# A change to a kernel

A Trainium2 kernel in raw Bass. Each change is traced through the code before it is run; then its result is given, and at the end why.

## The inputs

From the reference program:

~~~python
kernel_name = 'mk_xattn_seq_d1_seqx_r2_51e4e8'
~~~

The reference program's inputs, by name, type and shape:

~~~text
x: float32 [4, 2048, 640]
ctx_768: float32 [4, 154, 384]
L0_xattn_Wq: float32 [640, 640]
L0_xattn_Wk: float32 [384, 640]
L0_xattn_Wv: float32 [384, 640]
L0_xattn_Wq_ca: float32 [4, 640]
L0_xattn_Wk_ca: float32 [384, 640]
L0_xattn_Wv_ca: float32 [384, 640]
L0_xattn_Wout: float32 [640, 640]
L0_xattn_b_out: float32 [640]
~~~

## The kernel

This version passes the check below. Parts that the changes do not touch are left out, as marked.

~~~python
from contextlib import ExitStack
import numpy as np
import concourse.bass as bass
from concourse import mybir
F32 = mybir.dt.float32
F32R = mybir.dt.float32r
ACT = mybir.ActivationFunctionType
ALU = mybir.AluOpType
AX_X = mybir.AxisListType.X
B, S, HID = 4, 2048, 640
HEADS, DH = 8, 80
CAD, TOK, CTX = 384, 4, 154
KEYS = CTX - TOK
SCALE = float(DH) ** -0.5
P = 128
KT = HID // P
CT = CAD // P
CHUNK = 512
CHUNKS = S // CHUNK
ST = CHUNK // P
NST = S // P
VW = DH + 1
REM = KEYS - P
GRP = 4
HT = HEADS * TOK
HALF = HID // 2
BH = B * HT
ROW_OF = np.linspace(0, CAD - 1, S).astype(np.int64)
WIN0 = [int(ROW_OF[CHUNK * i]) for i in range(CHUNKS)]
WIN = max(int(ROW_OF[CHUNK * i + CHUNK - 1]) - WIN0[i] + 1 for i in range(CHUNKS))
TILE_HEADS = [[h for h in range(HEADS) if h * DH < (j + 1) * P and (h + 1) * DH > j * P] for j in range(KT)]
PAIRS = [(j, h) for j in range(KT) for h in TILE_HEADS[j]]
PAIR_AT = {jh: n for n, jh in enumerate(PAIRS)}
BANK_HEADS = [[0, 1, 2], [3, 4, 5], [6, 7]]
def score_runs():
    runs = []
    for bank, heads in enumerate(BANK_HEADS):
        for j in range(KT):
            own = [h for h in TILE_HEADS[j] if h in heads]
            if own:
                runs.append((bank, j, own[0], len(own)))
    return runs
RUNS = score_runs()
SLOTS = S // P
def turns():
    order = [("x", 0, kt) for kt in range(KT)] + [("q", 0, j) for j in range(KT)]
    for s in range(SLOTS):
        c, t = divmod(s, ST)
        ahead = c + 1 < CHUNKS
        if t == ST - 1 and ahead:
            order += [("q", c + 1, j) for j in range(KT)]
        order += [("p", s, part) for part in range(3)]
        if ahead:
            order += [("x", c + 1, kt) for kt in X_EARLY[t] + X_LATE[t]]
            if t == GATHER_AT:
                order.append(("gather", c + 1))
        if s == 0:
            order.append(("gather", 0))
        order += [("o", s, 0), ("o", s, 1)]
    used, copied, use, bank = [0, 0], [0, 0], {}, 1
    for name in order:
        bank = name[2] if name[0] == "o" else 1 - bank
        use[name] = (bank, used[bank], copied[bank])
        used[bank] += 1
        copied[bank] += name[0] != "o"
    return use, used, copied
X_EARLY = [[], [0], [2], []]
X_LATE = [[], [1], [3, 4], []]
GATHER_AT = 1
T_USE, T_USED, T_COPIED = turns()
T_HIGH = {}
for _use in T_USE:
    if _use[0] in "xq":
        T_HIGH[_use] = len(T_HIGH)
T_HIGHS = len(T_HIGH)
START = 1
GX = CHUNKS * KT
RUNG = 16
DIFF = TOK - 1
YW = HEADS * DIFF
SW = YW + 1
GYW = YW + TOK
PHASES, GROUPS = 2, 4
UNITS = CHUNKS * CT * GROUPS
M_BANKS = 3
T_BANK = 2
E_BUFS = 3
E_W = GROUPS * CAD
# ... lines 89 to 106 left out
class Steps:
    def __init__(self, eng, sem, rounds, per_round):
        self.eng, self.sem, self.base, self.per_round, self.n = eng, sem, rounds * per_round, per_round, 0
    def done(self, instruction):
        instruction.then_inc(self.sem, 1)
        self.n += 1
        self.eng.wait_ge(self.sem, self.base + self.n)
    def close(self):
        assert self.n == self.per_round, (self.n, self.per_round)
def cross_attention(nc, x, ctx, Wq, Wk, Wv, Wq_ca, Wk_ca, Wv_ca, Wout, b_out,
                    c_ident, c_head_of, c_block_of, c_pick, c_rem_of, c_last_row, c_hi_lo, c_spread, out):
    with ExitStack() as stack:
        def sb(name, shape, dt=F32):
            return stack.enter_context(nc.sbuf_tensor(name, shape, dt))
        def sem(name):
            return stack.enter_context(nc.semaphore(name))
# ... lines 123 to 128 left out
        vw2_b = sb("vw2_b", [3 * HT + 2, HID], F32R)
        vw2_all = nc.dram_tensor("vw2_all", (3, B * HT, HID), F32, kind="Internal").ap()
        gyw_b = sb("gyw_b", [P, len(PAIRS), GYW])
        gyw_all = nc.dram_tensor("gyw_all", (B, P, len(PAIRS) * GYW), F32, kind="Internal").ap()
        xc = sb("xc", [P, 2 * ST, HID])
        xt_h, xt_l = sb("xt_h", [P, KT, CHUNK], F32R), sb("xt_l", [P, KT, CHUNK], F32R)
        y_all = sb("y_all", [P, NST, HEADS, SW + 7])
        y_flat = y_all[:, :, :, :].rearrange("p s h n -> p (s h n)")
        wk = y_flat[:, 0:CT * HID].rearrange("p (k n) -> p k n", k=CT)
        wv = y_flat[:, CT * HID:2 * CT * HID].rearrange("p (k n) -> p k n", k=CT)
        ca_rows4 = sb("ca_rows4", [TOK, CAD])
        ctx_in = sb("ctx_in", [P, 2, CAD])
        ca_hl = sb("ca_hl", [P, 2, CT, TOK])
        cst = sb("cst", [P, CT, PHASES, P])
        ca_mat = sb("ca_mat", [P, PHASES, CAD], F32R)
# ... lines 144 to 166 left out
        work = sb("work", [P, E_BUFS * E_W])
# ... lines 168 to 179 left out
        xt = work[:, 0:KT * CHUNK].rearrange("p (k s) -> p k s", k=KT)
# ... lines 181 to 199 left out
        ps_t = stack.enter_context(nc.psum_tensor("ps_t", [P, 2, 512], F32))
        ps_s = stack.enter_context(nc.psum_tensor("ps_s", [P, 3, 512], F32))
        ps_w = stack.enter_context(nc.psum_tensor("ps_w", [P, 3, 512], F32))
# ... lines 203 to 214 left out
            sem("kv_in"), sem("enc_full"), sem("enc_ready"), sem("kv_full"), sem("keys_ready"),
            sem("vals_ready"), sem("v_rem_in"))
        keys_high = sem("keys_high")
        y_ones = sem("y_ones")
        xc_in = [sem("xc_in0"), sem("xc_in1")]
        cst_base, ca_base_full, ca_base_ready = sem("cst_base"), sem("ca_base_full"), sem("ca_base_ready")
        gx_turned, xt_copied, gx_used, y_copied, g_split, gt_full, g_ready = (
            sem("gx_turned"), sem("xt_copied"), sem("gx_used"), sem("y_copied"), sem("g_split"), sem("gt_full"),
            sem("g_ready"))
        max_full, max_free, cst_max, ca_full, ca_ready = (
            sem("max_full"), sem("max_free"), sem("cst_max"), sem("ca_full"), sem("ca_ready"))
        sc_full, w_ready, w_used, sums_full, ssum_ready, z_full, z_done = (
            sem("sc_full"), sem("w_ready"), sem("w_used"), sem("sums_full"), sem("ssum_ready"), sem("z_full"),
# ... lines 228 to 231 left out
        t_full, t_free = [sem("t_full0"), sem("t_full1")], [sem("t_free0"), sem("t_free1")]
# ... lines 233 to 239 left out
        SETUP_LOADS = 12
        KV_LOADS = 6
        block = stack.enter_context(nc.Block())
        def bank_of(use):
            return T_USE[use][0]
        def filled(b, use):
            return b * T_USED[T_USE[use][0]] + T_USE[use][1] + 1
        def before(b, use):
            return START + b * T_COPIED[T_USE[use][0]] + T_USE[use][2]
        def copied(b, use):
            return before(b, use) + 1
        gx_banks = [ps_t[:, 0, :], ps_t[:, 1, :]]
# ... lines 252 to 254 left out
        def gy(bank):
            return ps_w[:, bank, 0:2 * HEADS * GYW].rearrange("p (t h n) -> p t h n", t=2, h=HEADS)
        def unit(u):
            phase, v = divmod(u, UNITS)
            q, v = divmod(v, CT * GROUPS)
            ct, r = divmod(v, GROUPS)
            return phase, q, ct, r, ps_s[:, u % M_BANKS, :]
        @block.sync
        def _(sp):
            sp.dma_start(ident[:, :], c_ident).then_inc(su_wq_in, 16)
            sp.dma_start(stage_w, Wq.rearrange("(k p) n -> p k n", p=P)).then_inc(su_wq_in, 16)
            sp.dma_start(wk, Wk_ca.rearrange("(k p) n -> p k n", p=P)).then_inc(su_in, 16)
            sp.dma_start(wv, Wv_ca.rearrange("(k p) n -> p k n", p=P)).then_inc(su_in, 16)
            sp.wait_ge(kv2_ready, 1)
            sp.dma_start(stage_w, Wout.rearrange("(k p) n -> p k n", p=P)).then_inc(su_wout_in, 16)
            sp.wait_ge(gyw_out, 16)
            with sp.Fori(0, B) as b:
                sp.wait_ge(s2_ready, START + b)
                sp.dma_start(gyw_b[:, :, :].rearrange("p n k -> p (n k)"),
                             gyw_all[bass.ds(b, 1)].rearrange("a p n -> p (a n)")).then_inc(kv_in, 16)
                sp.dma_start(wk, Wk.rearrange("(k p) n -> p k n", p=P)).then_inc(kv_in, 16)
                sp.dma_start(wv, Wv.rearrange("(k p) n -> p k n", p=P)).then_inc(kv_in, 16)
                sp.dma_start(ctx_in[:, 0, :], ctx[bass.ds(b, 1), 0:P, :].rearrange("a p n -> p (a n)")).then_inc(kv_in, 16)
                sp.dma_start(ctx_in[0:REM, 1, :],
                             ctx[bass.ds(b, 1), P:KEYS, :].rearrange("a p n -> p (a n)")).then_inc(kv_in, 16)
                sp.dma_start(ca_rows4[:, :],
                             ctx[bass.ds(b, 1), KEYS:CTX, :].rearrange("a p n -> p (a n)")).then_inc(kv_in, 16)
                def load_x(i, k):
                    sp.dma_start(xc[:, k * ST:(k + 1) * ST, :],
                                 x_rows[bass.ds(b * CHUNKS + i, 1)].rearrange("a p t n -> p (a t) n")).then_inc(xc_in[k], 16)
                sp.wait_ge(y_ready, START + b * NST)
                sp.wait_ge(wo_ready, 1)
                load_x(0, 0)
                load_x(1, 1)
                for i in range(2, CHUNKS):
                    sp.wait_ge(gx_turned, b * GX + (i - 1) * KT)
                    load_x(i, i % 2)
                sp.wait_ge(vw2_out, 16 * 3)
                for r in range(3):
                    sp.dma_start(vw2_b[r * HT:(r + 1) * HT, :].bitcast(F32), vw2_all[r, bass.ds(b * HT, HT), :]).then_inc(vw2_in, 16)
                sp.wait_ge(vals_ready, b + 1)
                for q in range(GRP):
                    sp.dma_start(v_rem[q * REM:(q + 1) * REM, :, q, 0:DH],
                                 v_tail[:, :].rearrange("p (r q d) -> p r q d", r=2, q=GRP)[:, :, q, :]).then_inc(v_rem_in, 16)
                for i in range(2):
                    sp.wait_ge(gx_turned, b * GX + (i + 3) * KT)
                    load_x(i, i)
                for c in range(CHUNKS):
                    if c:
                        sp.wait_ge(t_full[bank_of(("gather", c - 1))], filled(b, ("gather", c - 1)))
                    sp.dma_start(pick[:, :], c_pick[c]).then_inc(pick_in, 16)
                    if 1 <= c < CHUNKS - 1:
                        sp.wait_ge(y_ready, START + b * SLOTS + c * ST)
                        load_x(c + 1, (c + 1) % 2)
        @block.tensor
        def _(pe):
            def mm(out, lhs, rhs, start, stop):
                return nc.tensor.matmul(out, lhs, rhs, start=start, stop=stop, skip_group_check=True)
            def mm3(out, lhs_h, lhs_l, rhs_h, rhs_l, start, stop):
                mm(out, lhs_h, rhs_h, start, False)
                mm(out, lhs_h, rhs_l, False, False)
                return mm(out, lhs_l, rhs_h, False, stop)
            def turned(out, in_):
                k = in_.shape[0]
                return nc.tensor.transpose(out, in_, ident[0:k, 0:k])
            pe.wait_ge(su_wq_in, 16 * 2)
            def turn_wq(dst, j):
                for k in range(KT):
                    last = turned(dst[:, k * P:(k + 1) * P], stage_w[:, k, j * P:(j + 1) * P])
                return last
# ... lines 325 to 356 left out
            def turn_x(k, kt, bank, full):
                for t in range(ST):
                    last = turned(bank[:, t * P:(t + 1) * P], xc[:, k * ST + t, kt * P:(kt + 1) * P])
                last.then_inc(full, 1)
            with pe.Fori(0, B) as b:
# ... lines 362 to 383 left out
                def turn_base(a):
                    for c in range(CT):
                        last = turned(ps_w[:, a, c * P:(c + 1) * P], cst[:, c, a, :])
                    last.then_inc(ca_base_full, 1)
                def products(i, kt):
                    pe.wait_ge(xt_copied, b * GX + i * KT + kt + 1)
                    if kt == 0 and i == 0:
                        pe.wait_ge(ca_base_ready, PHASES * (b + 1))
                    if kt == 0 and i:
                        pe.wait_ge(y_copied, (b * CHUNKS + i) * 2)
                    h0, hs, n0 = TILE_HEADS[kt][0], len(TILE_HEADS[kt]), PAIR_AT[(kt, TILE_HEADS[kt][0])]
                    for t in range(ST):
                        at = t % 2 * HEADS * GYW + h0 * GYW
                        last = mm(ps_w[:, t // 2, at:at + hs * GYW], xt[:, kt, t * P:(t + 1) * P],
                                  gyw_b[:, n0:n0 + hs, :].rearrange("p n k -> p (n k)"), kt == 0 and t % 2 == 0, kt == KT - 1)
                    last.then_inc(gx_used, 1)
                def turn_g(i):
                    pe.wait_ge(g_split, (b * CHUNKS + i + 1) * 2)
                    if i:
                        pe.wait_ge(g_ready, b * CHUNKS + i)
                    for t in range(ST):
                        last = turned(ps_w[:, 2, t * P:(t + 1) * P], gst[:, t, :, :].rearrange("p h k -> p (h k)"))
                    last.then_inc(gt_full, 1)
                def max_unit(u):
# ... lines 408 to 411 left out
                        pe.wait_ge(keys_ready, b + 1)
                    if phase == 0 and ct == 0 and r == 0:
                        pe.wait_ge(g_ready, b * CHUNKS + q + 1)
                    if phase and u % M_BANKS == T_BANK and u < UNITS + M_BANKS:
                        pe.wait_ge(ca_ready, b * PHASES + 1)
                    rows = slice(32 * r, 32 * r + RUNG * phase + 3 * TOK)
                    mm(bank, ca_mat[rows, phase, ct * P:(ct + 1) * P], g[rows, q * CHUNK:(q + 1) * CHUNK], True,
                       True).then_inc(max_full, 1)
                def max_units(first, n):
                    for u in range(first, first + n):
                        max_unit(u)
                per_chunk = CT * GROUPS
                for m in range(GX + 1):
                    if m < GX:
                        i, kt = divmod(m, KT)
                        if kt == 0:
                            pe.wait_ge(xc_in[i % 2], 16 * (b * CHUNKS + i // 2 + 1))
                        if m >= 2:
                            pe.wait_ge(xt_copied, b * GX + m - 1)
                        turn_x(i % 2, kt, gx_banks[m % 2], gx_turned)
                    if m == 1:
                        pe.wait_ge(cst_base, b + 1)
                        for a in range(PHASES):
                            turn_base(a)
                    if m >= 1:
                        i, kt = divmod(m - 1, KT)
# ... lines 438 to 446 left out
                def turn_ca(a):
                    pe.wait_ge(cst_max, b * PHASES + a + 1)
                    for c in range(CT):
                        last = turned(ps_s[:, T_BANK, c * P:(c + 1) * P], cst[:, c, a, :])
                    last.then_inc(ca_full, 1)
                def scores(a, st):
                    if st == 0:
                        pe.wait_ge(ca_ready, b * PHASES + a + 1)
                        if a == 0:
                            pe.wait_ge(y_copied, 2 * CHUNKS * (b + 1))
                    for p in range(2):
# ... lines 458 to 463 left out
                        last.then_inc(sc_full, 1)
                def weigh(a, st):
                    n = a * NST + st
                    pe.wait_ge(w_ready, b * PHASES * NST * 2 + n * 2 + 2)
                    if st == 0 and a == 0:
                        pe.wait_ge(y_ones, 2 * (b + 1))
                    if st == 0 and a:
                        pe.wait_ge(ssum_ready, b * PHASES + a)
                    for j in range(GROUPS):
                        last = mm(ps_w[32 * j:32 * (j + 1), 2, 0:CAD], y_all[:, st, 2 * j + a, :], e_buf[n % E_BUFS][:, j, :],
                                  st == 0, st == NST - 1)
                    last.then_inc(w_used, 1)
                def turn_z(a):
                    pe.wait_ge(ssum_ready, b * PHASES + a + 1)
                    for w in range(CHUNKS):
                        last = turned(z_banks[a][:, w * P:(w + 1) * P], ssum[:, WIN0[w]:WIN0[w] + WIN])
                    last.then_inc(z_full, 1)
# ... lines 481 to 492 left out
                        scores(1, st + 1)
                    weigh(1, st)
                    if st == 2:
                        turn_z(0)
                pe.wait_ge(v_rem_in, 16 * GRP * (b + 1))
                tile0, chunk0 = b * SLOTS, b * CHUNKS
                def turn_for_q(c, kts):
                    if 0 in kts:
                        pe.wait_ge(xc_in[c % 2], 16 * (b * CHUNKS + 2 + c // 2 + 1))
                    for kt in kts:
                        use = ("x", c, kt)
                        pe.wait_ge(t_free[bank_of(use)], before(b, use))
                        turn_x(c % 2, kt, ps_t[:, bank_of(use), :], t_full[bank_of(use)])
                def queries(c):
                    if c:
                        pe.wait_ge(ot_low, tile0 + c * ST - 1)
                    for j in range(KT):
                        use = ("q", c, j)
                        if j == 0:
                            pe.wait_ge(t_free[bank_of(use)], before(b, use))
                            pe.wait_ge(t_free[1 - bank_of(use)], before(b, ("q", c, 1)))
                        elif j > 1:
                            pe.wait_ge(t_free[bank_of(use)], before(b, use))
                        cols = slice(j * P, (j + 1) * P)
                        for kt in range(KT):
                            last = mm3(ps_t[:, bank_of(use), :], wq_h[:, kt, cols], wq_l[:, kt, cols], xt_h[:, kt, :],
                                       xt_l[:, kt, :], kt == 0, kt == KT - 1)
                        last.then_inc(t_full[bank_of(use)], 1)
                def gather(c):
                    use = ("gather", c)
                    pe.wait_ge(pick_in, 16 * (chunk0 + c + 1))
                    pe.wait_ge(p2c_ready, chunk0 + c + 1)
                    pe.wait_ge(t_free[bank_of(use)], before(b, use))
                    mm(ps_t[0:3 * HT, bank_of(use), :], p2_chunk[:, :], pick[:, :], True, True).then_inc(t_full[bank_of(use)], 1)
                def tile_scores(s):
                    c, t = divmod(s, ST)
                    if s:
                        pe.wait_ge(p_ready, tile0 + s)
                    seen = None
                    if s == 0:
                        pe.wait_ge(z_done, PHASES * (b + 1))
                    for bank, j, h0, hs in RUNS:
                        if t == 0:
                            pe.wait_ge(t_free[bank_of(("q", c, j))], copied(b, ("q", c, j)))
                        c0 = (h0 - BANK_HEADS[bank][0]) * KEYS
                        at = PAIR_AT[(j, h0)]
                        rows = slice(t * P, (t + 1) * P)
                        last = mm3(ps_s[:, bank, c0:c0 + hs * KEYS], qt_h[:, j, rows], qt_l[:, j, rows],
                                   keys_h[:, at:at + hs, :].rearrange("p h k -> p (h k)"),
                                   keys_l[:, at:at + hs, :].rearrange("p h k -> p (h k)"), bank != seen, True)
                        seen = bank
                    last.then_inc(s_full, 1)
                def turn_weights(s, parts):
                    if parts[0] == 0:
                        if s:
                            pe.wait_ge(ot_low, tile0 + s)
                        pe.wait_ge(p_ready, tile0 + s + 1)
                    else:
                        pe.wait_ge(rem_ready, tile0 + s + 1)
                    for part in parts:
                        use = ("p", s, part)
                        bank = bank_of(use)
                        pe.wait_ge(t_free[bank], before(b, use))
                        if part < 2:
                            for q in range(GRP):
                                last = turned(ps_t[:, bank, q * P:(q + 1) * P], probs[:, GRP * part + q, 0:P])
                        else:
                            for r in range(2):
                                last = turned(ps_t[0:GRP * REM, bank, r * P:(r + 1) * P],
                                              probs_rem[:, GRP * r:GRP * (r + 1), :].rearrange("p q k -> p (q k)"))
                        last.then_inc(t_full[bank], 1)
                def values(s):
                    banks = (2, 0)
                    for r in range(2):
                        use = ("p", s, r)
                        pe.wait_ge(t_free[bank_of(use)], copied(b, use))
                        if r == 1:
                            pe.wait_ge(ya_ready, START + tile0 + s)
                        for q in range(GRP):
                            h = GRP * r + q
                            mm(ps_w[:, banks[r], q * VW:(q + 1) * VW], probs_t[:, h, :], v_main[:, h, :], q == 0, False)
                    use = ("p", s, 2)
                    pe.wait_ge(t_free[bank_of(use)], copied(b, use))
                    for r in range(2):
                        mm(ps_w[:, banks[r], 0:GRP * VW], probs_t[0:GRP * REM, HEADS + r, :],
                           v_rem[:, r, :, :].rearrange("p q v -> p (q v)"), False, True).then_inc(ov_full, 1)
                def turn_o(s):
                    pe.wait_ge(on_ready, tile0 + s + 1)
                    for bank in range(2):
                        pe.wait_ge(t_free[bank], before(b, ("o", s, bank)))
                    for j in range(KT):
                        last = turned(ps_t_flat[:, j * P:(j + 1) * P], o_norm[:, j * P:(j + 1) * P])
                        if j in (3, 4):
                            last.then_inc(t_full[j - 3], 1)
                def project(s, half, kts=range(KT)):
                    c, t = divmod(s, ST)
                    if kts[0]:
                        pass
                    elif half == 0:
                        pe.wait_ge(ot_low, tile0 + s + 1)
                        if t == 0:
                            pe.wait_ge(t_free[bank_of(("gather", c))], copied(b, ("gather", c)))
                    else:
                        pe.wait_ge(y_ready, START + tile0 + s)
                    cols = slice(half * HALF, (half + 1) * HALF)
                    for kt in kts:
                        rows = slice(kt * P, (kt + 1) * P)
                        mm3(ps_w[:, half, 0:HALF], ot_h[:, s % 2, rows], ot_l[:, s % 2, rows], wo_h[:, kt, cols],
                            wo_l[:, kt, cols], kt == 0, False)
                    if kts[-1] == KT - 1:
                        mm(ps_w[:, half, 0:HALF], p2_rows[:, c % 2, t * P:(t + 1) * P], vw2_b[:, cols], False,
                           True).then_inc(y_full, 1)
                turn_for_q(0, range(KT))
                turn_z(1)
                queries(0)
                tile_scores(0)
                pe.wait_ge(vw2_in, 16 * 3 * (b + 1))
                for s in range(SLOTS):
                    c, t = divmod(s, ST)
                    if s + 1 < SLOTS:
                        if t == ST - 1:
                            queries(c + 1)
                        tile_scores(s + 1)
                    turn_weights(s, (0, 1))
                    if s:
                        project(s - 1, 0)
                    turn_weights(s, (2,))
                    if c + 1 < CHUNKS:
                        turn_for_q(c + 1, X_EARLY[t])
                    values(s)
                    if c + 1 < CHUNKS:
                        turn_for_q(c + 1, X_LATE[t])
                        if t == GATHER_AT:
                            gather(c + 1)
                    if s == 0:
                        gather(0)
                    if s:
                        project(s - 1, 1, range(0, 2))
                    turn_o(s)
                    if s:
# ... lines 633 to 636 left out
        def _(act):
# ... lines 638 to 644 left out
            ):
                act.dma_start(dst, src).then_inc(su_in, 16)
            for b in range(B):
                act.dma_start(o_tile[b * TOK:(b + 1) * TOK, 1, 0:CAD], ctx[b, KEYS:CTX, :]).then_inc(su_in, 16)
            act.wait_ge(gyw_ready, 1)
            act.dma_start(gyw_all.rearrange("b p n -> p b n"), gyw_raw.rearrange("p b n k -> p b (n k)")).then_inc(gyw_out, 16)
            act.wait_ge(vw2_ready, 1)
            for r, part in enumerate((vw2_h, vw2_l, vw2_h)):
                act.dma_start(vw2_all[r], part.bitcast(F32)).then_inc(vw2_out, 16)
            with act.Fori(0, B) as b:
                act.wait_ge(enc_full, b + 1)
                nc.scalar.activation(enc_t[:, :, :].rearrange("p c k -> p (c k)"), ps_t[:, 0, 0:CT * KEYS], copy).then_inc(enc_ready, 1)
                act.wait_ge(kv_full, b + 1)
                for half in range(2):
                    nc.scalar.activation(v_main[:, half * GRP:(half + 1) * GRP, 0:DH],
# ... lines 660 to 662 left out
                last.then_inc(vals_ready, 1)
                def copy_x(m):
                    i, kt = divmod(m, KT)
                    act.wait_ge(gx_turned, b * GX + m + 1)
                    if i:
                        act.wait_ge(gx_used, b * GX + m - KT + 1)
                    nc.scalar.activation(xt[:, kt, :], gx_banks[m % 2], copy).then_inc(xt_copied, 1)
                def copy_y(i):
                    for bank in range(2):
                        act.wait_ge(g_split, (b * CHUNKS + i) * 2 + bank + 1)
                        st = i * ST + 2 * bank
                        nc.scalar.activation(y_all[:, st:st + 2, :, 0:YW], gy(bank)[:, :, :, 0:YW], copy).then_inc(y_copied, 1)
                def copy_g(i):
                    act.wait_ge(gt_full, b * CHUNKS + i + 1)
                    nc.scalar.activation(g[:, i * CHUNK:(i + 1) * CHUNK], ps_w[:, 2, :], copy).then_inc(g_ready, 1)
                for m in range(GX):
                    i, kt = divmod(m, KT)
                    copy_x(m)
                    if m == 1:
                        for a in range(PHASES):
                            act.wait_ge(ca_base_full, b * PHASES + a + 1)
                            nc.scalar.activation(ca_mat[:, a, :], ps_w[:, a, 0:CAD], copy).then_inc(ca_base_ready, 1)
                    if i and kt == 0:
                        copy_y(i - 1)
                    if i and kt == 2:
                        copy_g(i - 1)
                copy_y(CHUNKS - 1)
                copy_g(CHUNKS - 1)
                for k in range(2):
                    act.wait_ge(stored[k], START + 16 * b * (SLOTS // 2))
                for a in range(PHASES):
                    for st in range(NST):
                        n = a * NST + st
                        if a and st == 1:
                            act.wait_ge(w_used, (b * PHASES + a) * NST)
                            nc.scalar.activation(ssum[:, :], sums, copy).then_inc(ssum_ready, 1)
                        for p in range(2):
                            act.wait_ge(sc_full, (b * PHASES * NST + n) * 2 + p + 1)
                            if n >= E_BUFS:
                                act.wait_ge(w_used, b * PHASES * NST + n - E_BUFS + 1)
                            nc.scalar.activation(e_buf[n % E_BUFS][:, 2 * p:2 * p + 2, :], score_banks[p], exp,
                                                 scale=SCALE).then_inc(w_ready, 1)
                act.wait_ge(w_used, (b + 1) * PHASES * NST)
                nc.scalar.activation(ssum[:, :], sums, copy).then_inc(ssum_ready, 1)
                tile0 = b * SLOTS
                def high(dst, use):
                    act.wait_ge(t_full[bank_of(use)], filled(b, use))
                    nc.scalar.activation(dst, ps_t[:, bank_of(use), :], copy).then_inc(t_high, 1)
                for kt in range(KT):
                    high(xt_h[:, kt, :], ("x", 0, kt))
                act.wait_ge(s2_ready, START + b + 1)
                nc.scalar.activation(p2[:, :, :], s2[:, :, :], exp, scale=SCALE).then_inc(e2_ready, 1)
                def turned_weights(dst, src, use):
                    act.wait_ge(t_full[bank_of(use)], filled(b, use))
                    nc.scalar.activation(dst, src, copy).then_inc(t_free[bank_of(use)], 1)
                def weights(s):
                    if s:
                        use = ("p", s - 1, 1)
                        act.wait_ge(t_full[bank_of(use)], filled(b, use))
                    act.wait_ge(nmax_ready, tile0 + s + 1)
                    for h in range(HEADS):
                        bank, c = h // 3, h % 3
                        last = nc.scalar.activation(probs[:, h, :], ps_s[:, bank, c * KEYS:(c + 1) * KEYS], exp,
                                                    bias=neg_max[:, s % 2, h:h + 1], scale=SCALE)
                    last.then_inc(p_ready, 1)
                def store(s):
                    act.wait_ge(y_ready, START + tile0 + s + 1)
                    act.dma_start(out_rows[bass.ds(tile0 + s, 1)].rearrange("a p n -> p (a n)"),
                                  o_tile[:, s % 2, :]).then_inc(stored[s % 2], 16)
# ... lines 732 to 734 left out
                for s in range(SLOTS):
# ... lines 736 to 744 left out
                    turned_weights(probs_t[0:GRP * REM, HEADS:HEADS + 2, :],
                                   ps_t[0:GRP * REM, bank_of(use), 0:2 * P].rearrange("p (r s) -> p r s", r=2), use)
                    if s > 1:
                        store(s - 2)
                    if c + 1 < CHUNKS:
                        for kt in X_EARLY[t] + X_LATE[t]:
                            high(xt_h[:, kt, :], ("x", c + 1, kt))
                    for bank in range(2):
                        act.wait_ge(t_full[bank], filled(b, ("o", s, bank)))
                    nc.scalar.activation(ot_h[:, s % 2, :], ps_t_flat[:, 0:HID], copy).then_inc(ot_high, 1)
                store(SLOTS - 2)
                store(SLOTS - 1)
            for k in range(2):
                act.wait_ge(stored[k], START + 16 * B * SLOTS // 2)
        @block.gpsimd
        def _(pool):
            for b in range(B):
                pool.wait_ge(kv_full, b + 1)
                nc.gpsimd.memset(y_all[:, :, :, YW:SW], 1.0).then_inc(y_ones, 1)
                nc.gpsimd.memset(y_all[:, :, :, SW:SW + 7], 0.0).then_inc(y_ones, 1)
        @block.vector
        def _(dve):
# ... lines 767 to 829 left out
            with dve.Fori(0, B) as b:
# ... lines 831 to 843 left out
                def k_psum(j):
                    return ps_s[:, j // 3, j % 3 * KEYS:(j % 3 + 1) * KEYS]
# ... lines 846 to 869 left out
                def unit_maxima(first, n):
                    for u in range(first, first + n):
                        _, q, ct, r, bank = unit(u)
                        dve.wait_ge(max_full, b * PHASES * UNITS + u + 1)
                        n = ct * GROUPS + r
                        v.tensor_reduce(unit_max[:, n, q:q + 1], bank, AX_X, ALU.max).then_inc(max_free, 1)
                maxima = Steps(dve, dve_max, b, 2 * PHASES)
                def place_maxima(a):
                    dve.wait_ge(max_free, b * PHASES * UNITS + (a + 1) * UNITS)
                    maxima.done(v.tensor_reduce(row_max[:, :, :].rearrange("p c r -> p (c r)"), unit_max[:, :, :], AX_X, ALU.max))
                    at = RUNG * a + 3 * TOK
                    high, low = by_rung[:, :, a, :, at], by_rung[:, :, a, :, at + 1]
                    maxima.done(v.tensor_scalar(high.bitcast(F32R), row_max[:, :, :], -1.0, None, ALU.mult))
                    v.scalar_tensor_tensor(low.bitcast(F32R), row_max[:, :, :], -1.0, high, ALU.mult, ALU.subtract).then_inc(cst_max, 1)
                    dve.wait_ge(ca_full, b * PHASES + a + 1)
                    v.tensor_copy(ca_mat[:, a, :], ps_s[:, T_BANK, 0:CAD]).then_inc(ca_ready, 1)
                per_chunk = CT * GROUPS
                for i in range(CHUNKS):
# ... lines 888 to 899 left out
                def head_means(a):
                    dve.wait_ge(z_full, b * PHASES + a + 1)
                    z = z_banks[a].rearrange("p (n k) -> p n k", k=32)
                    zs.done(v.reciprocal(z_rec[:, :], z[:, :, YW]))
                    v.tensor_tensor(z_norm[:, :, :], z[:, :, 0:YW],
                                    z_rec[:, :].unsqueeze(2).broadcast_to([WIN, CHUNKS * GROUPS, YW]), ALU.mult).then_inc(z_done, 1)
                    dve.wait_ge(z_done, b * PHASES + a + 1)
                    zs.done(v.tensor_reduce(s2_diff[:, a, :, :], z_norm[:, :, :].rearrange("p (w j) k -> p w k j", j=GROUPS),
                                            AX_X, ALU.add))
                head_means(0)
                tile0 = b * SLOTS
                def low(dst, high_part, use):
                    dve.wait_ge(t_high, b * T_HIGHS + T_HIGH[use] + 1)
                    v.tensor_tensor(dst, ps_t[:, bank_of(use), :], high_part, ALU.subtract).then_inc(t_free[bank_of(use)], 1)
                for kt in range(KT):
                    low(xt_l[:, kt, :], xt_h[:, kt, :], ("x", 0, kt))
                head_means(1)
                zs.close()
                steps = Steps(dve, dve_p2, b, 6)
                by_head = lambda a: a[:, :, :].rearrange("p w (h t) -> p (w h) t", t=TOK)
                spread_t = s2_max[:, :].unsqueeze(2).broadcast_to([WIN, CHUNKS * HEADS, TOK])
                diffs = s2_diff[:, 0, :, :].rearrange("p w (h t) -> p (w h) t", t=DIFF)
# ... lines 922 to 924 left out
                v.tensor_scalar(by_head(s2)[:, :, 0], s2_max[:, :], -1.0, None, ALU.mult)
                v.tensor_tensor(by_head(s2)[:, :, 1:TOK], diffs, spread_t[:, :, 0:DIFF], ALU.subtract).then_inc(s2_ready, 1)
                dve.wait_ge(e2_ready, b + 1)
                steps.done(v.tensor_reduce(s2_max[:, :], by_head(p2), AX_X, ALU.add))
# ... lines 929 to 936 left out
                def pick_window(c):
                    v.tensor_copy(p2_chunk[:, :], p2_rep[:, c, :, :].rearrange("p r n -> p (r n)")).then_inc(p2c_ready, 1)
                def picked(c):
                    use = ("gather", c)
                    dve.wait_ge(t_full[bank_of(use)], filled(b, use))
                    steps.done(v.tensor_copy(p2_rows[0:3 * HT, c % 2, :], ps_t[0:3 * HT, bank_of(use), :]))
                    low_rows = slice(2 * HT, 3 * HT)
                    v.tensor_tensor(p2_rows[low_rows, c % 2, :], ps_t[low_rows, bank_of(use), :], p2_rows[low_rows, c % 2, :],
                                    ALU.subtract).then_inc(t_free[bank_of(use)], 1)
                def maximum(s):
                    dve.wait_ge(s_full, tile0 + s + 1)
                    v.tensor_reduce(neg_max[:, s % 2, 0:6].rearrange("p (a h) -> p a h", a=2),
                                    ps_s[:, 0:2, 0:3 * KEYS].rearrange("p a (h k) -> p a h k", h=3), AX_X, ALU.max)
                    steps.done(v.tensor_reduce(neg_max[:, s % 2, 6:8], ps_s[:, 2, 0:2 * KEYS].rearrange("p (h k) -> p h k", h=2),
                                               AX_X, ALU.max))
                    v.tensor_scalar(neg_max[:, s % 2, :], neg_max[:, s % 2, :], -SCALE, None, ALU.mult).then_inc(nmax_ready, 1)
                def remaining(s):
                    dve.wait_ge(p_ready, tile0 + s + 1)
                    v.tensor_copy(probs_rem[:, :, :], probs[:, :, P:KEYS]).then_inc(rem_ready, 1)
                def turned_weights(s):
                    use = ("p", s, 1)
                    dve.wait_ge(t_full[bank_of(use)], filled(b, use))
                    v.tensor_copy(probs_t[:, GRP:HEADS, :],
                                  ps_t[:, bank_of(use), :].rearrange("p (r s) -> p r s", r=GRP)).then_inc(t_free[bank_of(use)], 1)
                def normalise(s):
                    for r in range(2):
                        dve.wait_ge(ov_full, (tile0 + s) * 2 + r + 1)
                        o = ps_w[:, 2 if r == 0 else 0, 0:GRP * VW].rearrange("p (q v) -> p q v", q=GRP)
                        steps.done(v.reciprocal(o_rec[:, r * GRP:(r + 1) * GRP], o[:, :, DH]))
                        last = v.tensor_tensor(o_norm[:, r * HALF:(r + 1) * HALF].rearrange("p (q d) -> p q d", q=GRP),
                                               o[:, :, 0:DH],
                                               o_rec[:, r * GRP:(r + 1) * GRP].unsqueeze(2).broadcast_to([P, GRP, DH]), ALU.mult)
                    last.then_inc(on_ready, 1)
                def add_rows(s, half):
                    c, t = divmod(s, ST)
                    if half == 0:
                        dve.wait_ge(stored[s % 2], START + 16 * (b * (SLOTS // 2) + s // 2))
                    dve.wait_ge(y_full, (tile0 + s) * 2 + half + 1)
                    cols = slice(half * HALF, (half + 1) * HALF)
                    v.tensor_tensor(o_tile[:, s % 2, cols], ps_w[:, half, 0:HALF], xc[:, c % 2 * ST + t, cols],
                                    ALU.add).then_inc((ya_ready, y_ready)[half], 1)
                pick_window(0)
                for j in range(KT):
                    low(qt_l[:, j, :], qt_h[:, j, :], ("q", 0, j))
                maximum(0)
                for s in range(SLOTS):
# ... lines 983 to 988 left out
                        maximum(s + 1)
                    turned_weights(s)
                    if s:
                        add_rows(s - 1, 0)
                    if c + 1 < CHUNKS:
                        for kt in X_EARLY[t]:
                            low(xt_l[:, kt, :], xt_h[:, kt, :], ("x", c + 1, kt))
                        if t == GATHER_AT:
                            pick_window(c + 1)
                    normalise(s)
                    if c + 1 < CHUNKS:
                        for kt in X_LATE[t]:
                            low(xt_l[:, kt, :], xt_h[:, kt, :], ("x", c + 1, kt))
                        if t == GATHER_AT:
                            picked(c + 1)
                    if s == 0:
                        picked(0)
                    dve.wait_ge(ot_high, tile0 + s + 1)
                    v.tensor_tensor(ot_l[:, s % 2, :], ps_t_flat[:, 0:HID], ot_h[:, s % 2, :], ALU.subtract).then_inc(ot_low, 1)
                    if s:
                        add_rows(s - 1, 1)
# ... lines 1010 to 1012 left out
_INS = ["x", "ctx_768", "L0_xattn_Wq", "L0_xattn_Wk", "L0_xattn_Wv", "L0_xattn_Wq_ca", "L0_xattn_Wk_ca",
        "L0_xattn_Wv_ca", "L0_xattn_Wout", "L0_xattn_b_out"]
_CONSTS = ["ident", "head_of", "block_of", "pick", "rem_of", "last_row", "hi_lo", "spread"]
def kernel(**inputs):
# ... lines 1017 to 1021 left out
    for name, a in [(n, inputs[n]) for n in _INS] + [(n, consts[n]) for n in _CONSTS]:
        a = np.ascontiguousarray(a)
        arrays[f"in_{name}_dram"] = a
        args.append(nc.dram_tensor(f"in_{name}_dram", a.shape, mybir.dt.from_np(a.dtype), kind="ExternalInput").ap())
    out = nc.dram_tensor("out_dram", (B, S, HID), F32, kind="ExternalOutput").ap()
# ... lines 1027 to 1030 left out
~~~

## The check

Each version is built for the chip and then run in the instruction-level simulator with its race detector on. The run must end, and the outputs must be finite and agree with the reference within bounds. A version can fail by a data race, a semaphore race, a deadlock, NaN or inf, wrong values, a read of memory that it has not written, or a refusal by the build. The simulator fills memory that was never written with NaN and refuses most reads of bytes that still belong to an earlier tile. The race detector takes semaphore waits and drains, with what follows from them, as order. Queue order serves between TensorE's matmuls and transposes, except in the row-tile case below; on another engine it does not order a compute instruction's write after an earlier compute instruction's read, whatever the distance. It also counts as data races, when nothing orders them, two engines on one PSUM bank and 32-partition quadrant, reads included; two matmuls from different row tiles of one tiling mode into one bank and quadrant; and two Pool instructions in which different Q7 cores both read or both write the same 16 partitions, the cores being counted from each operand's start partition. A wait on an engine's compute instruction covers its earlier compute instructions. Most reads of SBUF or PSUM bytes last written under another tensor's name are refused, padding included.

## Change 1, to the kernel above

~~~diff
--- before.py
+++ after.py
@@ -43,7 +43,7 @@
 RUNS = score_runs()
 SLOTS = S // P
 def turns():
-    order = [("x", 0, kt) for kt in range(KT)] + [("q", 0, j) for j in range(KT)]
+    order = [("q", 0, j) for j in range(KT)]
     for s in range(SLOTS):
         c, t = divmod(s, ST)
         ahead = c + 1 < CHUNKS
@@ -51,7 +51,6 @@
             order += [("q", c + 1, j) for j in range(KT)]
         order += [("p", s, part) for part in range(3)]
         if ahead:
-            order += [("x", c + 1, kt) for kt in X_EARLY[t] + X_LATE[t]]
             if t == GATHER_AT:
                 order.append(("gather", c + 1))
         if s == 0:
@@ -70,11 +69,14 @@
 T_USE, T_USED, T_COPIED = turns()
 T_HIGH = {}
 for _use in T_USE:
-    if _use[0] in "xq":
+    if _use[0] == "q":
         T_HIGH[_use] = len(T_HIGH)
 T_HIGHS = len(T_HIGH)
 START = 1
 GX = CHUNKS * KT
+X_ORDER = [1, 2, 3, 0]
+XC_LOADS = [3, 4]
+XC_AT = [2, 3, 3, 4]
 RUNG = 16
 DIFF = TOK - 1
 YW = HEADS * DIFF
@@ -132,6 +134,8 @@
         gyw_all = nc.dram_tensor("gyw_all", (B, P, len(PAIRS) * GYW), F32, kind="Internal").ap()
         xc = sb("xc", [P, 2 * ST, HID])
         xt_h, xt_l = sb("xt_h", [P, KT, CHUNK], F32R), sb("xt_l", [P, KT, CHUNK], F32R)
+        xt_raw = xt_l[:, :, :].bitcast(F32)
+        xt_all = nc.dram_tensor("xt_all", (B * CHUNKS, P, KT * CHUNK), F32, kind="Internal").ap()
         y_all = sb("y_all", [P, NST, HEADS, SW + 7])
         y_flat = y_all[:, :, :, :].rearrange("p s h n -> p (s h n)")
         wk = y_flat[:, 0:CT * HID].rearrange("p (k n) -> p k n", k=CT)
@@ -218,6 +222,8 @@
         y_ones = sem("y_ones")
         xc_in = [sem("xc_in0"), sem("xc_in1")]
         cst_base, ca_base_full, ca_base_ready = sem("cst_base"), sem("ca_base_full"), sem("ca_base_ready")
+        xt_stored = [sem(f"xt_stored{kt}") for kt in range(KT)]
+        xt_in, xt_high, xt_ready = sem("xt_in"), sem("xt_high"), sem("xt_ready")
         gx_turned, xt_copied, gx_used, y_copied, g_split, gt_full, g_ready = (
             sem("gx_turned"), sem("xt_copied"), sem("gx_used"), sem("y_copied"), sem("g_split"), sem("gt_full"),
             sem("g_ready"))
@@ -284,11 +290,25 @@
                                  x_rows[bass.ds(b * CHUNKS + i, 1)].rearrange("a p t n -> p (a t) n")).then_inc(xc_in[k], 16)
                 sp.wait_ge(y_ready, START + b * NST)
                 sp.wait_ge(wo_ready, 1)
-                load_x(0, 0)
-                load_x(1, 1)
-                for i in range(2, CHUNKS):
-                    sp.wait_ge(gx_turned, b * GX + (i - 1) * KT)
-                    load_x(i, i % 2)
+                for i in range(2):
+                    load_x(X_ORDER[i], X_ORDER[i] % 2)
+                for i in range(CHUNKS):
+                    for kt in range(KT):
+                        sp.wait_ge(xt_copied, b * GX + i * KT + kt + 1)
+                        sp.dma_start(xt_all[bass.ds(b * CHUNKS + X_ORDER[i], 1), :, kt * CHUNK:(kt + 1) * CHUNK].rearrange(
+                            "a p n -> p (a n)"), xt[:, kt, :]).then_inc(xt_stored[kt], 16)
+                    if i + 1 < CHUNKS:
+                        sp.wait_ge(gx_turned, b * GX + (i + 1) * KT)
+                        if i + 2 < CHUNKS:
+                            load_x(X_ORDER[i + 2], X_ORDER[i + 2] % 2)
+                        else:
+                            load_x(1, 1)
+                def load_xt(c):
+                    sp.dma_start(xt_raw.rearrange("p k s -> p (k s)"),
+                                 xt_all[bass.ds(b * CHUNKS + c, 1)].rearrange("a p n -> p (a n)")).then_inc(xt_in, 16)
+                for kt in range(KT):
+                    sp.wait_ge(xt_stored[kt], 16 * CHUNKS * (b + 1))
+                load_xt(0)
                 sp.wait_ge(vw2_out, 16 * 3)
                 for r in range(3):
                     sp.dma_start(vw2_b[r * HT:(r + 1) * HT, :].bitcast(F32), vw2_all[r, bass.ds(b * HT, HT), :]).then_inc(vw2_in, 16)
@@ -296,13 +316,14 @@
                 for q in range(GRP):
                     sp.dma_start(v_rem[q * REM:(q + 1) * REM, :, q, 0:DH],
                                  v_tail[:, :].rearrange("p (r q d) -> p r q d", r=2, q=GRP)[:, :, q, :]).then_inc(v_rem_in, 16)
-                for i in range(2):
-                    sp.wait_ge(gx_turned, b * GX + (i + 3) * KT)
-                    load_x(i, i)
                 for c in range(CHUNKS):
                     if c:
                         sp.wait_ge(t_full[bank_of(("gather", c - 1))], filled(b, ("gather", c - 1)))
                     sp.dma_start(pick[:, :], c_pick[c]).then_inc(pick_in, 16)
+                    if c + 1 < CHUNKS:
+                        use = ("q", c, KT - 1)
+                        sp.wait_ge(t_full[bank_of(use)], filled(b, use))
+                        load_xt(c + 1)
                     if 1 <= c < CHUNKS - 1:
                         sp.wait_ge(y_ready, START + b * SLOTS + c * ST)
                         load_x(c + 1, (c + 1) % 2)
@@ -415,7 +436,7 @@
                     if phase and u % M_BANKS == T_BANK and u < UNITS + M_BANKS:
                         pe.wait_ge(ca_ready, b * PHASES + 1)
                     rows = slice(32 * r, 32 * r + RUNG * phase + 3 * TOK)
-                    mm(bank, ca_mat[rows, phase, ct * P:(ct + 1) * P], g[rows, q * CHUNK:(q + 1) * CHUNK], True,
+                    mm(bank, ca_mat[rows, phase, ct * P:(ct + 1) * P], g[rows, X_ORDER[q] * CHUNK:(X_ORDER[q] + 1) * CHUNK], True,
                        True).then_inc(max_full, 1)
                 def max_units(first, n):
                     for u in range(first, first + n):
@@ -425,10 +446,11 @@
                     if m < GX:
                         i, kt = divmod(m, KT)
                         if kt == 0:
-                            pe.wait_ge(xc_in[i % 2], 16 * (b * CHUNKS + i // 2 + 1))
+                            k = X_ORDER[i] % 2
+                            pe.wait_ge(xc_in[k], 16 * (b * XC_LOADS[k] + i // 2 + 1))
                         if m >= 2:
                             pe.wait_ge(xt_copied, b * GX + m - 1)
-                        turn_x(i % 2, kt, gx_banks[m % 2], gx_turned)
+                        turn_x(X_ORDER[i] % 2, kt, gx_banks[m % 2], gx_turned)
                     if m == 1:
                         pe.wait_ge(cst_base, b + 1)
                         for a in range(PHASES):
@@ -496,13 +518,6 @@
                         turn_z(0)
                 pe.wait_ge(v_rem_in, 16 * GRP * (b + 1))
                 tile0, chunk0 = b * SLOTS, b * CHUNKS
-                def turn_for_q(c, kts):
-                    if 0 in kts:
-                        pe.wait_ge(xc_in[c % 2], 16 * (b * CHUNKS + 2 + c // 2 + 1))
-                    for kt in kts:
-                        use = ("x", c, kt)
-                        pe.wait_ge(t_free[bank_of(use)], before(b, use))
-                        turn_x(c % 2, kt, ps_t[:, bank_of(use), :], t_full[bank_of(use)])
                 def queries(c):
                     if c:
                         pe.wait_ge(ot_low, tile0 + c * ST - 1)
@@ -515,6 +530,8 @@
                             pe.wait_ge(t_free[bank_of(use)], before(b, use))
                         cols = slice(j * P, (j + 1) * P)
                         for kt in range(KT):
+                            if j == 0:
+                                pe.wait_ge(xt_ready, (chunk0 + c) * KT + kt + 1)
                             last = mm3(ps_t[:, bank_of(use), :], wq_h[:, kt, cols], wq_l[:, kt, cols], xt_h[:, kt, :],
                                        xt_l[:, kt, :], kt == 0, kt == KT - 1)
                         last.then_inc(t_full[bank_of(use)], 1)
@@ -602,7 +619,6 @@
                     if kts[-1] == KT - 1:
                         mm(ps_w[:, half, 0:HALF], p2_rows[:, c % 2, t * P:(t + 1) * P], vw2_b[:, cols], False,
                            True).then_inc(y_full, 1)
-                turn_for_q(0, range(KT))
                 turn_z(1)
                 queries(0)
                 tile_scores(0)
@@ -617,13 +633,9 @@
                     if s:
                         project(s - 1, 0)
                     turn_weights(s, (2,))
-                    if c + 1 < CHUNKS:
-                        turn_for_q(c + 1, X_EARLY[t])
                     values(s)
-                    if c + 1 < CHUNKS:
-                        turn_for_q(c + 1, X_LATE[t])
-                        if t == GATHER_AT:
-                            gather(c + 1)
+                    if c + 1 < CHUNKS and t == GATHER_AT:
+                        gather(c + 1)
                     if s == 0:
                         gather(0)
                     if s:
@@ -666,15 +678,16 @@
                     act.wait_ge(gx_turned, b * GX + m + 1)
                     if i:
                         act.wait_ge(gx_used, b * GX + m - KT + 1)
+                        act.wait_ge(xt_stored[kt], 16 * (b * CHUNKS + i))
                     nc.scalar.activation(xt[:, kt, :], gx_banks[m % 2], copy).then_inc(xt_copied, 1)
                 def copy_y(i):
                     for bank in range(2):
                         act.wait_ge(g_split, (b * CHUNKS + i) * 2 + bank + 1)
-                        st = i * ST + 2 * bank
+                        st = X_ORDER[i] * ST + 2 * bank
                         nc.scalar.activation(y_all[:, st:st + 2, :, 0:YW], gy(bank)[:, :, :, 0:YW], copy).then_inc(y_copied, 1)
                 def copy_g(i):
                     act.wait_ge(gt_full, b * CHUNKS + i + 1)
-                    nc.scalar.activation(g[:, i * CHUNK:(i + 1) * CHUNK], ps_w[:, 2, :], copy).then_inc(g_ready, 1)
+                    nc.scalar.activation(g[:, X_ORDER[i] * CHUNK:(X_ORDER[i] + 1) * CHUNK], ps_w[:, 2, :], copy).then_inc(g_ready, 1)
                 for m in range(GX):
                     i, kt = divmod(m, KT)
                     copy_x(m)
@@ -690,6 +703,8 @@
                 copy_g(CHUNKS - 1)
                 for k in range(2):
                     act.wait_ge(stored[k], START + 16 * b * (SLOTS // 2))
+                for kt in range(KT):
+                    act.wait_ge(xt_stored[kt], 16 * CHUNKS * (b + 1))
                 for a in range(PHASES):
                     for st in range(NST):
                         n = a * NST + st
@@ -708,8 +723,11 @@
                 def high(dst, use):
                     act.wait_ge(t_full[bank_of(use)], filled(b, use))
                     nc.scalar.activation(dst, ps_t[:, bank_of(use), :], copy).then_inc(t_high, 1)
+                def x_high(c, kt):
+                    act.wait_ge(xt_in, 16 * (b * CHUNKS + c + 1))
+                    nc.scalar.activation(xt_h[:, kt, :], xt_raw[:, kt, :], copy).then_inc(xt_high, 1)
                 for kt in range(KT):
-                    high(xt_h[:, kt, :], ("x", 0, kt))
+                    x_high(0, kt)
                 act.wait_ge(s2_ready, START + b + 1)
                 nc.scalar.activation(p2[:, :, :], s2[:, :, :], exp, scale=SCALE).then_inc(e2_ready, 1)
                 def turned_weights(dst, src, use):
@@ -748,7 +766,7 @@
                         store(s - 2)
                     if c + 1 < CHUNKS:
                         for kt in X_EARLY[t] + X_LATE[t]:
-                            high(xt_h[:, kt, :], ("x", c + 1, kt))
+                            x_high(c + 1, kt)
                     for bank in range(2):
                         act.wait_ge(t_full[bank], filled(b, ("o", s, bank)))
                     nc.scalar.activation(ot_h[:, s % 2, :], ps_t_flat[:, 0:HID], copy).then_inc(ot_high, 1)
@@ -911,8 +929,11 @@
                 def low(dst, high_part, use):
                     dve.wait_ge(t_high, b * T_HIGHS + T_HIGH[use] + 1)
                     v.tensor_tensor(dst, ps_t[:, bank_of(use), :], high_part, ALU.subtract).then_inc(t_free[bank_of(use)], 1)
+                def x_low(c, kt):
+                    dve.wait_ge(xt_high, (b * CHUNKS + c) * KT + kt + 1)
+                    v.tensor_tensor(xt_l[:, kt, :], xt_raw[:, kt, :], xt_h[:, kt, :], ALU.subtract).then_inc(xt_ready, 1)
                 for kt in range(KT):
-                    low(xt_l[:, kt, :], xt_h[:, kt, :], ("x", 0, kt))
+                    x_low(0, kt)
                 head_means(1)
                 zs.close()
                 steps = Steps(dve, dve_p2, b, 6)
@@ -971,6 +992,8 @@
                     c, t = divmod(s, ST)
                     if half == 0:
                         dve.wait_ge(stored[s % 2], START + 16 * (b * (SLOTS // 2) + s // 2))
+                        if t == 0:
+                            dve.wait_ge(xc_in[c % 2], 16 * (b * XC_LOADS[c % 2] + XC_AT[c]))
                     dve.wait_ge(y_full, (tile0 + s) * 2 + half + 1)
                     cols = slice(half * HALF, (half + 1) * HALF)
                     v.tensor_tensor(o_tile[:, s % 2, cols], ps_w[:, half, 0:HALF], xc[:, c % 2 * ST + t, cols],
@@ -992,13 +1015,13 @@
                         add_rows(s - 1, 0)
                     if c + 1 < CHUNKS:
                         for kt in X_EARLY[t]:
-                            low(xt_l[:, kt, :], xt_h[:, kt, :], ("x", c + 1, kt))
+                            x_low(c + 1, kt)
                         if t == GATHER_AT:
                             pick_window(c + 1)
                     normalise(s)
                     if c + 1 < CHUNKS:
                         for kt in X_LATE[t]:
-                            low(xt_l[:, kt, :], xt_h[:, kt, :], ("x", c + 1, kt))
+                            x_low(c + 1, kt)
                         if t == GATHER_AT:
                             picked(c + 1)
                     if s == 0:
~~~

### Trace

1. Hunks in order.
- `turns()`: the "x" uses leave `order`; `T_USE`, `T_USED`, `T_COPIED` for the two `ps_t` banks change. `T_HIGH` holds only "q".
- New constants `X_ORDER = [1,2,3,0]`, `XC_LOADS = [3,4]`, `XC_AT = [2,3,3,4]`.
- New F32 view `xt_raw` of `xt_l`, internal DRAM `xt_all`, semaphores `xt_stored[0..4]`, `xt_in`, `xt_high`, `xt_ready`.
- SP: reordered `load_x`, stores of `xt` to `xt_all`, `load_xt(c)`, removed late reloads.
- PE: `g` slice by `X_ORDER[q]`, new `xc_in` wait, `turn_for_q` removed, `xt_ready` waits in `queries`.
- ACT: `xt_stored` waits, permuted `copy_y`/`copy_g`, `x_high`.
- DVE: `x_low`, and an `xc_in` wait in `add_rows`.

2. Bank sequence. The start is bank 1, so q(0,0..4) take 0,1,0,1,0; at s=0 the p parts take 1,0,1, gather(0) takes 0, then o takes 0 and 1. For s=1: p 0,1,0, gather(1) 1, then o. At s=3: q(1,·) 0,1,0,1,0, p 1,0,1. PE program order is queries, parts 0-1, part 2, values, `gather(c + 1)`, `gather(0)`, `turn_o`, which matches `order`. `queries` waits on both banks at j=0 through `before(b, ("q", c, 1))`, and j=1 is bank 1, so it is covered. After o, `turn_weights` waits `ot_low >= tile0 + s` and `queries(c)` waits `ot_low >= tile0 + c*ST - 1`, which is o of the preceding tile (s-1 with s=3: value 3). Counts close.

3. What protected `ps_t` before q(0,0)? If the score phase lived in `ps_t`, the last `weigh` waited `w_ready` for all exps, so ACT's reads precede it. `turn_for_q(0)` gave no such protection; it relied on the same waits. `turn_z(1)` keeps its `ssum_ready` wait, and `tile_scores(0)` keeps `z_done`. Closed.

4. `t_high`. ACT's `high` now runs only for q uses; `x_high` increments `xt_high`. `T_HIGHS` is 20 per b, in q order. The ACT calls for later q are left out, but DVE's printed `low(qt_l...)` indexes by `T_HIGH[use]`, and the first five are 0..4. Consistent.

5. `xc` loads per b. Slot 1: chunk 1, then chunk 3 after `gx_turned >= b*GX+5`, then chunk 1 again after 15, then chunk 3 at c=2. That is 4. Slot 0: chunk 2, chunk 0 after 10, chunk 2 at c=1. That is 3. `XC_LOADS` agrees. PE's waits for i=0,1,2,3 are slot 1 load 1, slot 0 load 1, slot 1 load 2, slot 0 load 2. Right chunks each time, and `turn_x(X_ORDER[i] % 2, ...)` matches.
Overwrites: chunk 3 replaces chunk 1 after five turns (i=0 done); chunk 0 replaces chunk 2 after ten; chunk 1 replaces chunk 3 after fifteen. No slot is overwritten early.

6. Could two loads on one `xc_in` be in flight? Slot 1 load 3 goes out after `gx_turned` 15, behind PE's wait for load 2. Load 4 goes out after `y_ready` START+16b+8; tile 4 in DVE waited for load 3 (`XC_AT[1] = 3`). Slot 0 load 3 follows `y_ready` START+16b+4, after DVE's wait for load 2. In the next b, `y_ready >= START + (b+1)*16` follows waits for load 3 (chunk 2) and load 4 (chunk 3). The Trainium skill's page on DMA warns that two DMAs in flight on one semaphore can satisfy a wait falsely; that never arises here.

7. `add_rows` reads. Chunk 0 is slot 0 after load 2; chunk 1 slot 1 after 3; chunk 2 slot 0 after 3; chunk 3 slot 1 after 4. The t=0 half-0 wait precedes every read of the chunk on DVE. Removing `turn_for_q` removed PE's old wait, and this line replaces it.

8. Stores of `xt`. ACT writes `xt[:, kt]` and increments `xt_copied`; SP waits `b*GX + i*KT + kt + 1`, then stores. ACT's rewrite at i>0 waits `xt_stored[kt] >= 16*(b*CHUNKS+i)`. For i=1, b=0: 16, the first store. For i=3: 48. At most one store per kt is in flight. `e_buf` shares `work`; ACT waits all five at `16*CHUNKS*(b+1)` before any exp. For i=0 of the next b those same waits hold.
Cycle? At i=0 SP needs `xt_copied` 1..5, then `gx_turned` 5, then loads chunk 3. PE's i=1 uses chunk 2, already loaded; ACT's i=1 needs only i=0 stores, issued before SP's `gx_turned` wait. At i=3 there is only storing. No cycle.

9. DRAM read-after-write. Does `load_xt` see landed data? SP waits every `xt_stored[kt] >= 16*CHUNKS*(b+1)` before `load_xt(0)`, so each of the 64 per-kt increments has fully arrived. The DMA page of the Trainium skill says only the full count means landed; that count is used. Row `b*CHUNKS + X_ORDER[i]` is written and `b*CHUNKS + c` read, same [P, KT*CHUNK] layout. A transposed x in fp32 passes through ACT's copy unchanged.

10. `xt_l` as landing buffer. `load_xt(c+1)` overwrites it after `t_full` reaches `filled(b, ("q", c, KT-1))`, PE's last query matmul; TensorE matmuls complete in order. Before that PE waited `xt_ready` for all five, so DVE's in-place read/write and ACT's read (via `xt_high`) are past. `xt_h` is rewritten only after `xt_in`, which follows the same chain. Next b: `load_xt(0)` is behind `y_ready` of all sixteen tiles. `xt_in` has one load in flight at a time.

11. In-place `x_low`: input `xt_raw[:, kt, :]` and output `xt_l[:, kt, :]` are identical addresses, both fp32 width, in SBUF; the two inputs start at partition 0. A same-address overlap is not the shifted partial overlap the VectorE page warns of. `bitcast(F32)` on an F32R tensor for DMA is the form `vw2_b` uses, and the matmul reads what DVE wrote as F32R. Legal.

12. Counts of `xt_high` and `xt_ready`: ACT order kt 0,1 at t=1 and 2,3,4 at t=2; DVE order 0 | 1 | 2 | 3,4. Monotone; `queries(c)` waits `(chunk0+c)*KT+kt+1`. Chunk 3 ends at 20 per b.

13. SP loop deadlock? c=0: pick(0), q(0,4), `load_xt(1)`, needed by ACT at s=1. c=1: gather(0), pick(1), then q(1,4) at PE s=3; gather(1) at s=1 has its pick already. Then `load_xt(2)`, `y_ready` of 4 tiles (DVE s=4), `load_x(2, 0)`. c=2: gather(1), pick(2), before PE's gather(2) at s=5; q(2,4) at s=7; `load_xt(3)` for ACT s=9. c=3: pick(3) after `y_ready` 8 tiles (DVE s=8), gather(3) at s=9. No cycle. At the front, PE's `v_rem_in` wait follows SP's `load_xt(0)`, whose inputs come from the gx phase. Closed.

14. Permuted `g` and `y_all`. `g_ready` count q+1 means chunk `X_ORDER[q]` is written; `max_unit` reads that slice. Maxima are reduced over q, so column position is irrelevant. `copy_y` writes tiles `X_ORDER[i]*ST`; `scores` waits all `y_copied`. `copy_y(0)` now lands over `wk`/`wv` in other tiles, but ACT is past `kv_full` and PE's products. The bodies of `split_g` and `scores` are left out; printed uses of `gst` are chunk-local.

15. Does anything else live in `xt_l` when `load_xt(0)` arrives earlier than DVE's old first write? Of the printed views, `xt` sits in `work` and `wk`, `wv` in `y_flat`; none is on `xt_l`. The remaining allocations are not visible, `v_tail` among them, which SP reads after `load_xt(0)`. No printed line shows an overlap.

16. Weighing: no fault found. The riskiest new access is the DMA into `xt_l` by `load_xt(c + 1)` while `queries(c)` reads it; the `t_full` wait on `("q", c, KT - 1)` closes it. The leftover doubt is an unseen alias. The forecast is a pass.

Verdict before the run: it passes the check (chance of passing: 84 in 100).

### Result

The version passed the check. It also gave the right result on a Trainium2 chip.

## Why change 1 passed

A near version failed with a data race:

~~~text
RaceCondition: Single-core race (core 0)
WRITE(work) without proper synchronization with prior op READ(work) that updates xt_stored0 to 64, but this WRITE only waited on xt_stored0 >= 48. The prior op is SDMA packets on HWDGE queue of SP (qSPDynamicHW) engines 0,1,2,3,4,5,6,7,8,9,10,11,12,13,14,15 (#31 on engine 0).
[cut]
~~~

From that version to this one:

~~~diff
--- before.py
+++ after.py
@@ -704,4 +704,6 @@
                 for k in range(2):
                     act.wait_ge(stored[k], START + 16 * b * (SLOTS // 2))
+                for kt in range(KT):
+                    act.wait_ge(xt_stored[kt], 16 * CHUNKS * (b + 1))
                 for a in range(PHASES):
                     for st in range(NST):
~~~

The easiest place to break is `work`. `xt` is a view of it, and SP now reads `xt` by DMA into `xt_all`. The exponentials then overwrite the same bytes through `e_buf`. That alias is likely: the `e_buf` definition is left out, but `work` is sized `E_BUFS * E_W`.

Inside the chunk loop ACT's rewrite waits `act.wait_ge(xt_stored[kt], 16 * (b * CHUNKS + i))`. For b=0 and i=3 that is 48, which covers three stores. The fourth store raises `xt_stored[kt]` to 64 and no later `copy_x` of that b waits for it. The added `act.wait_ge(xt_stored[kt], 16 * CHUNKS * (b + 1))` demands 64 for all five semaphores before the first exponential.

The near version lacks just those two lines. Its message names a WRITE of `work` that "only waited on xt_stored0 >= 48" against an SP DMA read that brings it to 64. The write is likely the first exponential into `e_buf[0]`.

The deciding rule comes from the message and the check: a compute instruction's write needs a semaphore order after an SP DMA's read. The Trainium skill's DMA page adds that only the full increment means the DMA has landed. The same wait also covers `copy_x` at i=0 of the next b, which has no `xt_stored` wait of its own.

The trace in hindsight. Step 8 decided it: it found that `e_buf` shares `work` and that ACT waits for all five semaphores before any exponential. The near version's message confirms this place. Step 16 instead ranked the DMA into `xt_l` as riskiest; the wait on `("q", c, KT - 1)` does close that one.

Recounted: slot 1 gets 4 loads and slot 0 gets 3; 20 q uses per b; 64 per `xt_stored` semaphore in b=0.

Step 8's alias and step 3's "If the score phase lived in `ps_t`" rest on left-out lines, as does part of step 14. Step 15's open doubt about another tenant of `xt_l` is settled by the pass as far as the checker sees; the right result on the chip agrees.

To carry over. When a buffer that is reused under another view gains a DMA reader, check that the next writer through that other view waits for the last DMA's full count, since the per-iteration waits inside the loop stop one store short.
